# A change to a kernel

A Trainium2 kernel in Tile for eight cores. Each change is traced through the code before it is run; then its result is given, and at the end why.

## The inputs

From the reference program:

~~~python
kernel_name = 'mk_xattn_seq_d1_seqx_r2_fa052a'
~~~

The reference program's inputs, by name, type and shape, before any split over the cores:

~~~text
x: bfloat16 [16, 512, 640]
ctx_2048: bfloat16 [16, 512, 1024]
L0_xattn_to_q_w: bfloat16 [640, 640]
L0_xattn_to_k_w: bfloat16 [1024, 640]
L0_xattn_to_v_w: bfloat16 [1024, 640]
L0_xattn_to_k_object_w: bfloat16 [1024, 640]
L0_xattn_to_v_object_w: bfloat16 [1024, 640]
L0_xattn_to_k_others_w: bfloat16 [1024, 640]
L0_xattn_to_v_others_w: bfloat16 [1024, 640]
L0_xattn_to_k_ip_w: bfloat16 [1024, 640]
L0_xattn_to_v_ip_w: bfloat16 [1024, 640]
L0_xattn_to_out_w: bfloat16 [640, 640]
L0_xattn_to_out_b: bfloat16 [640]
~~~

## The kernel

This version passes the check below.

~~~python
from contextlib import ExitStack
import concourse.bass as bass
from concourse import mybir
from concourse.libnrt import (
    PhysicalAddress,
    get_dma_mask_from_physical,
    logical_to_physical_core_id,
)
from concourse.masks import make_identity
BF = mybir.dt.bfloat16
F32 = mybir.dt.float32
AF = mybir.ActivationFunctionType
ALU = mybir.AluOpType
AX = mybir.AxisListType
PFX = "L0_xattn_to_"
SCALE = 32.0 ** -0.5
GROUPS = [list(range(8))]
SEGS = [("txt", 0, 77), ("obj", 77, 81), ("oth", 81, 85), ("ip", 85, 512)]
WK = {"txt": PFX + "k_w", "obj": PFX + "k_object_w", "oth": PFX + "k_others_w", "ip": PFX + "k_ip_w"}
WV = {"txt": PFX + "v_w", "obj": PFX + "v_object_w", "oth": PFX + "v_others_w", "ip": PFX + "v_ip_w"}
def input_shard_spec():
    allc = ("core_a", "core_b", "hbm")
    return {"x": (allc, None, None), "ctx_2048": (allc, None, None)}
def send_to_rank0(tc, cc, sem, gather, src, slot_of, store):
    for arm in tc.SwitchCoreId([mybir.EngineType.Pool, mybir.EngineType.SP], n=256):
        rank = arm.logical % 8
        first = arm.logical - rank
        node = arm.node_id_4
        me = int(arm) % 128
        zero = logical_to_physical_core_id(first, node, trn_type="TRN2")
        if rank == 0:
            total = 0
            for r in range(1, 8):
                ps = logical_to_physical_core_id(first + r, node, trn_type="TRN2")
                total += bin(get_dma_mask_from_physical(ps, zero)).count("1")
            cc.wait_inc(sem, total, acquire=[gather])
            store()
        else:
            pa = PhysicalAddress.from_phys(zero, node_id=node)
            cc.remote_dma(
                slot_of(rank), src, remote_sem=sem, pid=pa.pnc, routing_id=pa.rid,
                dma_engine_mask=get_dma_mask_from_physical(me, zero),
            )
def plain_attention(tc, ins, emit_out):
    nc = tc.nc
    x, ctx = ins["x"], ins["ctx_2048"]
    with ExitStack() as st:
        cst = st.enter_context(tc.tile_pool(name="pl_c", bufs=1))
        wp = st.enter_context(tc.tile_pool(name="pl_w", bufs=2))
        io = st.enter_context(tc.tile_pool(name="pl_io", bufs=1))
        wk = st.enter_context(tc.tile_pool(name="pl_t", bufs=2))
        ps = st.enter_context(tc.tile_pool(name="pl_ps", bufs=2, space=bass.MemoryType.PSUM))
        ident = cst.tile([128, 128], BF, name="pl_ident")
        make_identity(nc, ident[:])
        wq = cst.tile([128, 5, 640], BF, name="pl_wq")
        nc.sync.dma_start(out=wq[:], in_=ins[PFX + "q_w"].rearrange("(k p) n -> p k n", p=128))
        wo = cst.tile([128, 5, 640], BF, name="pl_wo")
        nc.sync.dma_start(out=wo[:], in_=ins[PFX + "out_w"].rearrange("(k p) n -> p k n", p=128))
        bias = cst.tile([128, 640], BF, name="pl_bias")
        nc.sync.dma_start(out=bias[:], in_=ins[PFX + "out_b"][:].unsqueeze(0).to_broadcast([128, 640]))
        for b in range(2):
            xs = io.tile([128, 4, 640], BF, name="pl_xs")
            nc.sync.dma_start(out=xs[:], in_=x[b].rearrange("(t p) c -> p t c", p=128))
            cs = io.tile([128, 4, 1024], BF, name="pl_cs")
            nc.sync.dma_start(out=cs[:], in_=ctx[b].rearrange("(t p) c -> p t c", p=128))
            xT = io.tile([128, 5, 512], BF, name="pl_xT")
            cT = io.tile([128, 8, 512], BF, name="pl_cT")
            for dst, srct, n in ((xT, xs, 5), (cT, cs, 8)):
                for k in range(n):
                    for t in range(4):
                        pt = ps.tile([128, 128], BF, name="pl_tp")
                        nc.tensor.transpose(pt[:], srct[:, t, k * 128:(k + 1) * 128], ident[:])
                        nc.vector.tensor_copy(dst[:, k, t * 128:(t + 1) * 128], pt[:])
            QT = io.tile([128, 5, 512], BF, name="pl_QT")
            KT = io.tile([128, 5, 512], BF, name="pl_KT")
            for c in range(5):
                pq = ps.tile([128, 512], F32, name="pl_mm")
                for k in range(5):
                    nc.tensor.matmul(pq[:], wq[:, k, c * 128:(c + 1) * 128], xT[:, k, :], start=(k == 0), stop=(k == 4))
                nc.scalar.copy(QT[:, c, :], pq[:])
            V = io.tile([128, 4, 640], BF, name="pl_V")
            cTm = io.tile([128, 8, 4, 128], BF, name="pl_cTm")
            nc.vector.memset(cTm[:], 0.0)
            for si, (s, lo, hi) in enumerate(SEGS):
                h1 = min(hi, 128)
                nc.vector.tensor_copy(cTm[:, :, si, lo:h1], cT[:, :, lo:h1])
            for s, lo, hi in SEGS:
                w = wp.tile([128, 8, 640], BF, name="pl_wkv")
                nc.sync.dma_start(out=w[:], in_=ins[WK[s]].rearrange("(k p) n -> p k n", p=128))
                for c in range(5):
                    pk = ps.tile([128, 512], F32, name="pl_mm")
                    for k in range(8):
                        nc.tensor.matmul(pk[:, lo:hi], w[:, k, c * 128:(c + 1) * 128], cT[:, k, lo:hi], start=(k == 0), stop=(k == 7))
                    nc.scalar.copy(KT[:, c, lo:hi], pk[:, lo:hi])
            vacc = io.tile([128, 640], F32, name="pl_vacc")
            for si, (s, lo, hi) in enumerate(SEGS):
                w = wp.tile([128, 8, 640], BF, name="pl_wkv")
                nc.sync.dma_start(out=w[:], in_=ins[WV[s]].rearrange("(k p) n -> p k n", p=128))
                for t in range(4 if s == "ip" else 1):
                    for h0 in (0, 320):
                        pv = ps.tile([128, 512], F32, name="pl_mm")
                        for k in range(8):
                            lhs = cTm[:, k, si, :] if t == 0 else cT[:, k, t * 128:(t + 1) * 128]
                            nc.tensor.matmul(pv[:, :320], lhs, w[:, k, h0:h0 + 320], start=(k == 0), stop=(k == 7))
                        if t > 0:
                            nc.vector.tensor_copy(V[:, t, h0:h0 + 320], pv[:, :320])
                        elif si == 0:
                            nc.vector.tensor_copy(vacc[:, h0:h0 + 320], pv[:, :320])
                        elif si < 3:
                            nc.vector.tensor_tensor(vacc[:, h0:h0 + 320], pv[:, :320], vacc[:, h0:h0 + 320], ALU.add)
                        else:
                            nc.vector.tensor_tensor(V[:, 0, h0:h0 + 320], pv[:, :320], vacc[:, h0:h0 + 320], ALU.add)
            for qt in range(4):
                attn = wk.tile([128, 640], BF, name="pl_attn")
                for h in range(20):
                    g, r0 = h // 4, 32 * (h % 4)
                    s_ps = ps.tile([128, 512], F32, name="pl_mm")
                    nc.tensor.matmul(s_ps[:], QT[r0:r0 + 32, g, qt * 128:(qt + 1) * 128], KT[r0:r0 + 32, g, :], start=True, stop=True)
                    m = wk.tile([128, 4], F32, name="pl_m")
                    for si, (s, lo, hi) in enumerate(SEGS):
                        nc.vector.tensor_reduce(m[:, si:si + 1], s_ps[:, lo:hi], AX.X, ALU.max)
                    nm = wk.tile([128, 4], F32, name="pl_nm")
                    nc.vector.tensor_scalar(nm[:], m[:], -SCALE, None, ALU.mult)
                    l = wk.tile([128, 4], F32, name="pl_l")
                    p = wk.tile([128, 512], BF, name="pl_p")
                    for si, (s, lo, hi) in enumerate(SEGS):
                        nc.scalar.activation(p[:, lo:hi], s_ps[:, lo:hi], AF.Exp, bias=nm[:, si:si + 1], scale=SCALE, accum_out=l[:, si:si + 1])
                    rl = wk.tile([128, 4], F32, name="pl_rl")
                    nc.vector.reciprocal(rl[:], l[:])
                    pn = wk.tile([128, 512], BF, name="pl_pn")
                    for si, (s, lo, hi) in enumerate(SEGS):
                        nc.vector.tensor_scalar(pn[:, lo:hi], p[:, lo:hi], rl[:, si:si + 1], None, ALU.mult)
                    pt = ps.tile([128, 4, 128], BF, name="pl_tp")
                    for t in range(4):
                        nc.tensor.transpose(pt[:, t, :], pn[:, t * 128:(t + 1) * 128], ident[:])
                    pT = wk.tile([128, 4, 128], BF, name="pl_pT")
                    nc.vector.tensor_copy(pT[:], pt[:])
                    po = ps.tile([128, 32], F32, name="pl_po")
                    for t in range(4):
                        nc.tensor.matmul(po[:], pT[:, t, :], V[:, t, h * 32:(h + 1) * 32], start=(t == 0), stop=(t == 3))
                    nc.scalar.copy(attn[:, h * 32:(h + 1) * 32], po[:])
                pa = ps.tile([128, 5, 128], BF, name="pl_tp")
                for k in range(5):
                    nc.tensor.transpose(pa[:, k, :], attn[:, k * 128:(k + 1) * 128], ident[:])
                aT = wk.tile([128, 5, 128], BF, name="pl_aT")
                nc.vector.tensor_copy(aT[:], pa[:])
                ob = wk.tile([128, 640], BF, name="pl_ob", bufs=3)
                xb = wk.tile([128, 640], F32, name="pl_xb")
                nc.vector.tensor_tensor(xb[:], xs[:, qt, :], bias[:], ALU.add)
                for h0 in (0, 320):
                    pj = ps.tile([128, 512], F32, name="pl_mm")
                    for k in range(5):
                        nc.tensor.matmul(pj[:, :320], aT[:, k, :], wo[:, k, h0:h0 + 320], start=(k == 0), stop=(k == 4))
                    nc.vector.tensor_tensor(ob[:, h0:h0 + 320], pj[:, :320], xb[:, h0:h0 + 320], ALU.add)
                emit_out(b, qt, ob)
def kernel(tc, ins, outs):
    nc = tc.nc
    out = outs[0].rearrange("b s c -> (b s) c")
    gather = nc.dram_tensor("gather", [8, 8, 128, 640], BF)
    with tc.collective(replica_groups=GROUPS, shared_outs=[gather[:]], sems=8) as cc:
        cc.wait_entry_barrier(synchronizes=[gather[:]])
        def emit_out(b, qt, ob):
            n = b * 4 + qt
            nc.sync.dma_start(out=out[n * 128:(n + 1) * 128, :], in_=ob[:])
            send_to_rank0(tc, cc, cc.sems[n], gather[:, n], ob[:], lambda r: gather[r, n],
                          lambda: nc.sync.dma_start(
                              out=out.rearrange("(r n p) c -> r n p c", r=8, n=8)[1:8, n], in_=gather[1:8, n]))
        plain_attention(tc, ins, emit_out)
~~~

## The check

Each version is built for the chip and then run in the instruction-level simulator with its race detector on. The run must end, and the outputs must be finite and agree with the reference within bounds. A version can fail by a data race, a semaphore race, a deadlock, NaN or inf, wrong values, a read of memory that it has not written, or a refusal by the build. The simulator fills memory that was never written with NaN and refuses most reads of bytes that still belong to an earlier tile. Tile gives a tile its slot at its first write; tiles of one tag take their slots in the order in which the code first writes them, while other ready work may be reordered; a deadlock over slots is found when the kernel is built.

## Change 1, to the kernel above

~~~diff
--- before.py
+++ after.py
@@ -153,6 +153,255 @@
                         nc.tensor.matmul(pj[:, :320], aT[:, k, :], wo[:, k, h0:h0 + 320], start=(k == 0), stop=(k == 4))
                     nc.vector.tensor_tensor(ob[:, h0:h0 + 320], pj[:, :320], xb[:, h0:h0 + 320], ALU.add)
                 emit_out(b, qt, ob)
+Q_W, OUT_W, OUT_B = PFX + "q_w", PFX + "out_w", PFX + "out_b"
+KSEG = ["txt", "obj", "oth"]
+def fast_attention(tc, ins, emit_out):
+    nc = tc.nc
+    x, ctx = ins["x"], ins["ctx_2048"]
+    st = ExitStack()
+    cst = st.enter_context(tc.tile_pool(name="c", bufs=1))
+    big = st.enter_context(tc.tile_pool(name="big", bufs=6))
+    r_p = st.enter_context(tc.tile_pool(name="r", bufs=78))
+    t_p = st.enter_context(tc.tile_pool(name="t", bufs=3))
+    o_p = st.enter_context(tc.tile_pool(name="o", bufs=2))
+    s_ps = st.enter_context(tc.tile_pool(name="sps", bufs=5, space=bass.MemoryType.PSUM))
+    m_ps = st.enter_context(tc.tile_pool(name="mps", bufs=3, space=bass.MemoryType.PSUM))
+    def row():
+        return r_p.tile([128, 512], BF, name="R")
+    def big_tile(shape=(128, 8, 640)):
+        return big.tile(list(shape), BF, name="big")
+    rl_all = cst.tile([128, 8, 20, 4], F32, name="rl_all")
+    xn = [cst.tile([128, 4, 640], BF, name=f"xn{b}") for b in range(2)]
+    wq = cst.tile([128, 5, 640], BF, name="wq")
+    bias = cst.tile([128, 640], BF, name="bias")
+    def load_x(eng, b):
+        for h in range(2):
+            eng.dma_start(out=xn[b][:, 2 * h:2 * h + 2], in_=x[b, 256 * h:256 * h + 256].rearrange("(t p) c -> p t c", p=128))
+    def load_ctx(eng, dst, b):
+        v = ctx[b].rearrange("(qb qi) (cb r) -> cb qi qb r", qi=32, cb=4)
+        for cb in range(4):
+            eng.dma_start(out=dst[32 * cb:32 * cb + 32], in_=v[cb])
+    def load_w(eng, name):
+        w = big_tile()
+        v = ins[name].rearrange("(cb t ci) n -> cb ci t n", cb=4, t=8)
+        for cb in range(4):
+            eng.dma_start(out=w[32 * cb:32 * cb + 32], in_=v[cb])
+        return w
+    load_x(nc.sync, 0)
+    nc.scalar.dma_start(out=wq[:], in_=ins[Q_W].rearrange("(t p) n -> p t n", p=128))
+    cs = [big_tile((128, 16, 256)), None]
+    load_ctx(nc.sync, cs[0], 0)
+    wkip = load_w(nc.sync, WK["ip"])
+    wvip = load_w(nc.sync, WV["ip"])
+    cs[1] = big_tile((128, 16, 256))
+    load_ctx(nc.sync, cs[1], 1)
+    load_x(nc.sync, 1)
+    wk = {s: load_w(nc.sync, WK[s]) for s in KSEG}
+    wv = {s: load_w(nc.sync, WV[s]) for s in KSEG}
+    wo = big_tile((128, 5, 640))
+    nc.sync.dma_start(out=wo[:], in_=ins[OUT_W].rearrange("(t p) n -> p t n", p=128))
+    nc.sync.dma_start(out=bias[:], in_=ins[OUT_B][:].unsqueeze(0).to_broadcast([128, 640]))
+    ident = cst.tile([128, 128], BF, name="ident")
+    make_identity(nc, ident[:])
+    rem = cst.tile([128, 8, 86], BF, name="rem")
+    txt = cst.tile([128, 8, 154], BF, name="txt")
+    sml = cst.tile([128, 8, 96], BF, name="sml")
+    oo = cst.tile([128, 8, 16], BF, name="oo")
+    vip = [cst.tile([128, 3, 20, 33], BF, name=f"vip{b}") for b in range(2)]
+    vmix = [cst.tile([128, 4, 20, 33], BF, name=f"vmix{b}") for b in range(2)]
+    srem = cst.tile([128, 20, 33], BF, name="srem")
+    stxt = cst.tile([128, 20, 33], BF, name="stxt")
+    ssml = cst.tile([128, 20, 33], BF, name="ssml")
+    nc.gpsimd.memset(sml[:], 0.0)
+    cT = [[], []]
+    for b in range(2):
+        for t in range(8):
+            c = row()
+            nc.vector.transpose(c[:].rearrange("p (a c) -> p a c", c=32), cs[b][:, :, t * 32:(t + 1) * 32])
+            cT[b].append(c)
+            nc.gpsimd.tensor_copy(txt[:, t, b * 77:(b + 1) * 77], c[:, 0:77])
+            nc.gpsimd.tensor_copy(oo[:, t, :].rearrange("p (s b n) -> p s b n", s=2, b=2)[:, :, b, :], c[:, 77:85].rearrange("p (s n) -> p s n", s=2))
+            nc.gpsimd.tensor_copy(rem[:, t, b * 43:(b + 1) * 43], c[:, 469:512])
+    nc.gpsimd.tensor_copy(sml[:, :, 0:26], txt[:, :, 128:154])
+    nc.gpsimd.tensor_copy(sml[:, :, 32:40], oo[:, :, 0:8])
+    nc.gpsimd.tensor_copy(sml[:, :, 64:72], oo[:, :, 8:16])
+    for v in vmix:
+        nc.gpsimd.memset(v[:], 0.0)
+    for v in vip:
+        nc.gpsimd.memset(v[:, :, :, 32:33], 1.0)
+    for v in (srem, stxt, ssml):
+        nc.gpsimd.memset(v[:, :, 32:33], 1.0)
+    xT, QT, KT = {}, {}, {}
+    def evac(eng, out, in_):
+        (eng.copy if eng is nc.scalar else eng.tensor_copy)(out, in_)
+    def x_transpose(b, k, eng):
+        ps = m_ps.tile([128, 512], BF, name="mm")
+        for t in range(4):
+            nc.tensor.transpose(ps[:, t * 128:(t + 1) * 128], xn[b][:, t, k * 128:(k + 1) * 128], ident[:])
+        xT[b, k] = row()
+        evac(eng, xT[b, k][:], ps[:])
+    def q_proj(b, ct, eng):
+        ps = m_ps.tile([128, 512], F32, name="mm")
+        for k in range(5):
+            nc.tensor.matmul(ps[:], wq[:, k, ct * 128:(ct + 1) * 128], xT[b, k][:], start=(k == 0), stop=(k == 4))
+        QT[b, ct] = row()
+        evac(eng, QT[b, ct][:], ps[:])
+    def k_tile(b, ct):
+        if (b, ct) not in KT:
+            KT[b, ct] = row()
+        return KT[b, ct]
+    def k_ip(b, ct, eng):
+        ps = m_ps.tile([128, 512], F32, name="mm")
+        for k in range(8):
+            nc.tensor.matmul(ps[:, :427], wkip[:, k, ct * 128:(ct + 1) * 128], cT[b][k][:, 85:512], start=(k == 0), stop=(k == 7))
+        evac(eng, k_tile(b, ct)[:, :427], ps[:, :427])
+    def k_small(ct):
+        ps = m_ps.tile([128, 512], F32, name="mm")
+        v = ps[:, :170].rearrange("p (b n) -> p b n", b=2)
+        for s, lo, n, src in (("txt", 0, 77, txt[:, :, :]), ("obj", 77, 4, oo[:, :, 0:8]), ("oth", 81, 4, oo[:, :, 8:16])):
+            for k in range(8):
+                nc.tensor.matmul(v[:, :, lo:lo + n], wk[s][:, k, ct * 128:(ct + 1) * 128], src[:, k, :].rearrange("p (b n) -> p b n", b=2), start=(k == 0), stop=(k == 7))
+        for b in range(2):
+            nc.vector.tensor_copy(k_tile(b, ct)[:, 427:512], v[:, b, :])
+    def v_block(lhs, w, m, dst, h0):
+        ps = m_ps.tile([128, 512], F32, name="mm")
+        for k in range(8):
+            nc.tensor.matmul(ps[:m, :320], lhs(k), w[:, k, h0:h0 + 320], start=(k == 0), stop=(k == 7))
+        nc.vector.tensor_copy(dst[:m, h0 // 32:h0 // 32 + 10, 0:32], ps[:m, :320].rearrange("p (h d) -> p h d", d=32))
+    def v_small(h0):
+        ps = m_ps.tile([128, 512], F32, name="mm")
+        for k in range(8):
+            for j, s in enumerate(KSEG):
+                nc.tensor.matmul(ps[32 * j:32 * j + 32, :320], sml[:, k, 32 * j:32 * j + 32], wv[s][:, k, h0:h0 + 320], start=(k == 0), stop=(k == 7), tile_position=(0, 32 * j))
+        nc.vector.tensor_copy(ssml[:96, h0 // 32:h0 // 32 + 10, 0:32], ps[:96, :320].rearrange("p (h d) -> p h d", d=32))
+    def v_moves():
+        for b in range(2):
+            nc.sync.dma_start(out=vmix[b][0:43, 0], in_=srem[b * 43:(b + 1) * 43])
+        nc.sync.dma_start(out=vmix[0][43:120, 1], in_=stxt[0:77])
+        nc.sync.dma_start(out=vmix[1][43:94, 1], in_=stxt[77:128])
+        nc.sync.dma_start(out=vmix[1][94:120, 1], in_=ssml[0:26])
+        for b in range(2):
+            nc.sync.dma_start(out=vmix[b][120:124, 2], in_=ssml[32 + 4 * b:36 + 4 * b])
+            nc.sync.dma_start(out=vmix[b][124:128, 3], in_=ssml[64 + 4 * b:68 + 4 * b])
+    P = {}
+    def burst(b, qh, g, pair):
+        tiles = [s_ps.tile([128, 2, 256], F32, name="s") for _ in range(4)]
+        qs = slice(qh * 256, qh * 256 + 256)
+        for i in range(2):
+            kt = 2 * pair + i
+            for j in range(4):
+                r = slice(32 * j, 32 * j + 32)
+                nc.tensor.matmul(tiles[j][:, i, :], KT[b, g][r, kt * 128:(kt + 1) * 128], QT[b, g][r, qs], start=True, stop=True)
+        for j in range(4):
+            p = row()
+            nc.scalar.activation(p[:].rearrange("p (a c) -> p a c", a=2), tiles[j][:], AF.Exp, scale=SCALE)
+            P[b, qh, g, pair, j] = p
+    attn = {}
+    def pv(b, g, qt):
+        if g == 0:
+            attn[b, qt] = o_p.tile([128, 640], BF, name="attn", bufs=4)
+        t = t_p.tile([128, 4, 4, 32], BF, name="t")
+        n = b * 4 + qt
+        qh, q0 = qt // 2, (qt % 2) * 128
+        for u in range(2):
+            ps = m_ps.tile([128, 512], F32, name="mm")
+            o = ps[:, :264].rearrange("p (h s d) -> p h s d", h=2, s=4)
+            for i in range(2):
+                j = 2 * u + i
+                h = 4 * g + j
+                def lhs(kt):
+                    a = (kt % 2) * 256 + q0
+                    return P[b, qh, g, kt // 2, j][:, a:a + 128]
+                nc.tensor.matmul(o[:, i], lhs(3), vmix[b][:, :, h, :], start=True, stop=False)
+                for kt in range(3):
+                    nc.tensor.matmul(o[:, i, 0, :], lhs(kt), vip[b][:, kt, h, :], start=False, stop=(kt == 2))
+            rl = rl_all[:, n, 4 * g + 2 * u:4 * g + 2 * u + 2, :]
+            nc.vector.reciprocal(rl, o[:, :, :, 32])
+            nc.vector.tensor_tensor(t[:, 2 * u:2 * u + 2], o[:, :, :, 0:32], rl.unsqueeze(3).to_broadcast([128, 2, 4, 32]), ALU.mult)
+        t2 = t_p.tile([128, 4, 2, 32], BF, name="t2")
+        nc.vector.tensor_tensor(t2[:], t[:, :, 0:2, :], t[:, :, 2:4, :], ALU.add)
+        nc.vector.tensor_tensor(attn[b, qt][:, g * 128:(g + 1) * 128].rearrange("p (h d) -> p h d", d=32), t2[:, :, 0, :], t2[:, :, 1, :], ALU.add)
+    def out_proj(b, qt):
+        xb = o_p.tile([128, 640], F32, name="xb")
+        nc.gpsimd.tensor_tensor(xb[:], xn[b][:, qt, :], bias[:], ALU.add)
+        pt = m_ps.tile([128, 5, 128], BF, name="mm")
+        for k in range(5):
+            nc.tensor.transpose(pt[:, k, :], attn[b, qt][:, k * 128:(k + 1) * 128], ident[:])
+        aT = o_p.tile([128, 5, 128], BF, name="aT")
+        nc.vector.tensor_copy(aT[:], pt[:])
+        ob = o_p.tile([128, 640], BF, name="ob", bufs=3)
+        for h0 in (0, 320):
+            ps = m_ps.tile([128, 512], F32, name="mm")
+            for k in range(5):
+                nc.tensor.matmul(ps[:, :320], aT[:, k, :], wo[:, k, h0:h0 + 320], start=(k == 0), stop=(k == 4))
+            nc.vector.tensor_tensor(ob[:, h0:h0 + 320], ps[:, :320], xb[:, h0:h0 + 320], ALU.add)
+        emit_out(b, qt, ob)
+    bursts = [(0, 0, g, 0) for g in range(5)] + [(0, 0, g, 1) for g in range(5)]
+    bursts += [(b, qh, g, pair) for b, qh in ((0, 1), (1, 0), (1, 1)) for g in range(5) for pair in range(2)]
+    items = []
+    def add(cost, first, last, fn, *a):
+        items.append((cost, first, last, fn, a))
+    def vip_items(b):
+        for t in range(3):
+            for h0 in (0, 320):
+                add(1.32, 0, 99, v_block, lambda k, t=t: cT[b][k][:, 85 + t * 128:213 + t * 128], wvip, 128, vip[b][:, t], h0)
+    for ct in range(1, 5):
+        add(1.8, 0, ct, k_ip, 0, ct, nc.vector)
+    vip_items(0)
+    for k in range(5):
+        add(.35, 0, 99, x_transpose, 1, k, nc.vector)
+    for ct in range(5):
+        add(1.35, 0, 99, q_proj, 1, ct, nc.vector)
+    for ct in range(5):
+        add(1.1, 3, 5 + ct, k_small, ct)
+    for h0 in (0, 320):
+        add(1.32, 0, 99, v_block, lambda k: rem[:, k, :], wvip, 86, srem, h0)
+    for ct in range(5):
+        add(1.8, 3, 20 + 2 * ct, k_ip, 1, ct, nc.vector)
+    for h0 in (0, 320):
+        add(1.32, 0, 99, v_block, lambda k: txt[:, k, 0:128], wv["txt"], 128, stxt, h0)
+    for h0 in (0, 320):
+        add(1.4, 0, 99, v_small, h0)
+    add(0, 0, 99, v_moves)
+    vip_items(1)
+    for b in range(2):
+        for qh in range(2):
+            for g in range(5):
+                last = bursts.index((b, qh, g, 1))
+                for qt in (2 * qh, 2 * qh + 1):
+                    add(.58, last + 1, 99, pv, b, g, qt)
+                    if g == 4:
+                        add(2.0, last + 1, 99, out_proj, b, qt)
+    with tc.manual_schedule(engines={mybir.EngineType.PE}):
+        for k in range(5):
+            x_transpose(0, k, nc.scalar)
+        for ct in range(5):
+            q_proj(0, ct, nc.scalar)
+        k_ip(0, 0, nc.scalar)
+        left = list(items)
+        total = sum(i[0] for i in left) - 8
+        done = 0.0
+        for n, bu in enumerate(bursts):
+            rest = []
+            for it in left:
+                if it[2] <= n:
+                    it[3](*it[4])
+                    done += it[0]
+                else:
+                    rest.append(it)
+            left = rest
+            burst(*bu)
+            goal = total * (n + 1) / 40 + min(n + 1, 39 - n, 10) * 1.0
+            while left and done + left[0][0] / 2 <= goal:
+                pick = next((i for i, it in enumerate(left) if it[1] <= n), None)
+                if pick is None:
+                    break
+                it = left.pop(pick)
+                it[3](*it[4])
+                done += it[0]
+        for it in left:
+            it[3](*it[4])
+    return rl_all, st
 def kernel(tc, ins, outs):
     nc = tc.nc
     out = outs[0].rearrange("b s c -> (b s) c")
@@ -165,4 +414,5 @@
             send_to_rank0(tc, cc, cc.sems[n], gather[:, n], ob[:], lambda r: gather[r, n],
                           lambda: nc.sync.dma_start(
                               out=out.rearrange("(r n p) c -> r n p c", r=8, n=8)[1:8, n], in_=gather[1:8, n]))
-        plain_attention(tc, ins, emit_out)
+        rl_all, st = fast_attention(tc, ins, emit_out)
+        st.close()
~~~

### Trace

1. Hunks in order.
- Hunk 1a adds `fast_attention`'s pools: `c`, `big` (6 slots), `r` (78 slots, tag `R`), `t`, `o`, `sps` (5 banks) and `mps` (3 banks).
- Hunk 1b adds the loads of x, context and weights.
- Hunk 1c adds the context transposes and the staging tiles `txt`, `oo`, `rem`, `sml`, `vip`, `vmix`.
- Hunk 1d adds the projection helpers and `v_moves`.
- Hunk 1e adds `burst`, `pv` and `out_proj`.
- Hunk 1f adds the `items` list and the loop under `tc.manual_schedule(engines={mybir.EngineType.PE})`.
- Hunk 2 calls the new function and then `st.close()`.

2. Space, in bytes per partition.
- Pool `c`: 2560 + 10240 + 6400 + 1280 + 256 + 1376 + 2464 + 1536 + 256 + 7920 + 10560 + 3960 = 48808.
- Pool `big`: 6 × 10240 = 61440. Pool `r`: 78 × 1024 = 79872.
- Pool `t`: 3 × (1024 + 512) = 4608. Pool `o`: 5120 + 5120 + 2560 + 3840 = 16640.
- The total is 211368. The Trainium skill's SBUF page gives about 208 KiB usable, which is about 212,800, so the sum fits with about 1,400 bytes spare, before any padding. PSUM uses 5 + 3 = 8 banks, which is exactly all of it.

3. Do the context transposes agree with the weight layout? `load_ctx` puts qi on partitions within block cb. The 32×32 transposes give `c[32cb+ri, 32qb+qi]` = ctx[32qb+qi, 256cb+32t+ri]. `load_w` uses `"(cb t ci) n -> cb ci t n"`, so the weight on that partition is channel 256cb+32t+ci. The contraction matches.

4. Do the key order and value order agree? KT columns 0:427 are tokens 85..511, 427:504 text, 504:508 object, 508:512 others. Tile kt=3 therefore holds 43 ip, 77 text, 4 and 4 keys. `v_moves` fills `vmix` rows 0:43, 43:120, 120:124 and 124:128 in segments 0..3. Batch 1 text comes from `stxt[77:128]` (51 rows) and `ssml[0:26]`. The ones column travels with the moved rows and the rest of `vmix` is zero, so the sums per segment are right.

5. Accumulation flags. In `pv` the i=0 group ends before i=1 issues `start=True` in that bank, so the cleared bits belong to a finished sum. In `v_small` the three interleaved groups lie in different 32-partition quadrants, and the PSUM page says such groups in one bank are independent. In `burst` each row tile j writes its own bank `tiles[j]`, so no two row tiles meet in a bank.

6. `big` slots. First writes run cs0, wkip, wvip, cs1, wk txt, wk obj, then wk oth, wv txt, wv obj, wv oth, wo. Slots come from a free pool: wk oth follows cs0's transposes and wv txt follows cs1's. The last three can take the wk slots after `k_small`, which stands before `v_small` in `items`. No cycle arises here.

7. Row slots are the next question. A burst writes four `row()` tiles, one `activation` per j. A P tile is last read by `pv`, for both query tiles of its half. Can the 78 slots carry every P tile written before the first `pv`? That depends on when the loop emits the first `pv`.

8. Costs ahead of the first `pv` in `items`: 7.2 (k_ip 0) + 7.92 (vip 0) + 1.75 + 6.75 + 5.5 (k_small) + 2.64 (rem) + 9.0 (k_ip 1) + 2.64 + 2.8 + 0 + 7.92 (vip 1) = 54.12. The 40 `pv` cost 23.2 and the 8 `out_proj` cost 16, so the sum is 93.32 and `total` is 85.32. The pick is the first eligible item in list order; the earlier items have `first` of 0 or 3, so after burst 3 none is skipped and no `pv` overtakes them.

9. Run the goal.
- n=0: 2.133 + 1 = 3.13, so two `k_ip` are emitted (done 3.6).
- n=2: 6.40 + 3 = 9.40, so the last `k_ip` and two `vip` blocks are emitted (done 9.84).
- n=9: 21.33 + 10 = 31.33, around `k_small` and rem.
- n=19: 42.66 + 10 = 52.66, still inside `vip_items(1)`.
- n=20: 44.79 + 10 = 54.79; `vip_items(1)` ends at 54.12 and one `pv` follows (54.41 ≤ 54.79), then 54.70 + .29 stops.

So the PE order holds bursts 0..20 before the first `pv`, and that `pv` covers only qt=0, g=0. Its tiles still wait for qt=1.

10. Rows wanted by then: 21 × 4 = 84 P tiles, none released, against `bufs=78`. Bursts 0..19 alone want 80. Other rows are live as well: the eight cT of batch 1 until `vip_items(1)`, five QT and five KT of batch 1, and those of batch 0 still to be used. `k_small` allocates KT of both batches through `k_tile(b, ct)`.

11. Where does it stop? After burst 14 the demand is 60 P + 8 + 5 + 5 + 6 (QT and KT of batch 0 for g = 2 partly used, 3, 4) = 84, already above 78. So around burst 13 or 14 an `activation` finds no slot for `p`.

12. Can anything free a slot from there? Batch 0's remaining QT and KT wait for bursts up to 19. cT of batch 1 waits for items emitted up to n=20. P waits for `pv` after burst 20. Each stands later in the PE order. The blocked `activation` holds its `sps` bank; with five banks and four per burst, the next burst's matmuls soon lack a bank and the PE stream stops. Even if all non-P rows came free, burst 19's last two exps would lack slots and burst 20 could obtain only three banks.

13. Could the scheduler hoist `pv` ahead of the blocked burst? The loop sits in `tc.manual_schedule(engines={mybir.EngineType.PE})`, whose name and argument fix the PE order as written; its body is left out. With that order the cycle is: exp waits for a row, the row for `pv`, `pv` for a burst, the burst for a score bank, the bank for the exp.

14. Remaining places. `emit_out` and the gather are unchanged. `out_proj` adds on GpSimd from SBUF only, which is legal. `st.close()` comes after all tracing. Exp without a maximum depends on score sizes, which the printed lines do not give.

15. Weighing. Layouts, flags, weight slots and space hold up. The row pool does not: 84 tiles are required before the first `pv`, with 78 slots and a pinned PE order. This is met while slots are assigned, before any value is computed. The forecast is a slot deadlock found at the build; the main doubt is whether the PE order is really pinned.

Verdict before the run: it deadlocks (chance of passing: 12 in 100).

### Result

The version deadlocked.

~~~text
concourse.bass_interp.DeadlockException: Deadlock detected!
Tile xb_2615 (needed by I-2616, InstTensorTensor from kernel.py::326) is waiting for a slot of tag 'xb' (without tag= or offset=, a tile's tag is its name) of pool 'o' (bufs=2); all of that tag's slots are held by xb_1623, xb_1984.
Tile R_1022 (needed by I-1023, InstActivation from kernel.py::297) is waiting for a slot of tag 'R' (without tag= or offset=, a tile's tag is its name) of pool 'r' (bufs=78); all of that tag's slots are held by R_1018, R_1020, R_239, R_244, R_249, R_254, R_259, R_264, R_269, R_274, R_348, R_356, R_364, R_389, R_391, R_393, R_395, R_417, R_431, R_433, R_435, R_437, R_448, R_462, R_464, R_466, R_468, R_479, R_513, R_515, R_517, R_519, R_553, R_555, R_557, R_559, R_621, R_635, R_637, R_639, R_641, R_670, R_698, R_712, R_714, R_716, R_718, R_726, R_754, R_768, R_770, R_772, R_774, R_782, R_790, R_ [cut]
Tile s_1049 (needed by I-1053, InstMatmult from kernel.py::294) is waiting for a slot of tag 's' (without tag= or offset=, a tile's tag is its name) of pool 'sps' (bufs=5); all of that tag's slots are held by s_1008, s_1009, s_1046, s_1047, s_1048.
If the tiles on a line above must be live at the same time, raise bufs= for their tag or give some of them another tag.
Core 0, ins I-1025, InstActivation from kernel.py::297 deadlocked waiting for instruction I-1023, InstActivation from kernel.py::297 to start in instruction I-1025
Core 0, ins I-1054, InstMatmult from kernel.py::294 deadlocked waiting for instruction I-1053, InstMatmult from kernel.py::294 to start in instruction I-1054
Core 0, ins I-1055, InstMatmult from kernel.py::294 deadlocked waiting for instruction I-1054, InstMatmult from kernel.py::294 to start in instruction I-1055
Core 0, ins I-1059, InstActivation from kernel.py::297 deadlocked waiting for instruction I-1054, InstMatmult from kernel.py::294 to complete in instruction I-1059
[cut]
~~~

## Trying a fix

Steps 8 to 12 found this: `R_1022`, wanted by the exp of I-1023, finds tag `R`'s 78 slots held; score tile `s_1049` then lacks one of 5. The first `pv` must come earlier; step 2's spare of about 1,400 bytes allows no adequate pool increase.

~~~diff
--- before.py
+++ after.py
@@ -349,14 +349,8 @@
         add(1.8, 0, ct, k_ip, 0, ct, nc.vector)
     vip_items(0)
-    for k in range(5):
-        add(.35, 0, 99, x_transpose, 1, k, nc.vector)
-    for ct in range(5):
-        add(1.35, 0, 99, q_proj, 1, ct, nc.vector)
     for ct in range(5):
         add(1.1, 3, 5 + ct, k_small, ct)
     for h0 in (0, 320):
         add(1.32, 0, 99, v_block, lambda k: rem[:, k, :], wvip, 86, srem, h0)
-    for ct in range(5):
-        add(1.8, 3, 20 + 2 * ct, k_ip, 1, ct, nc.vector)
     for h0 in (0, 320):
         add(1.32, 0, 99, v_block, lambda k: txt[:, k, 0:128], wv["txt"], 128, stxt, h0)
@@ -364,6 +358,13 @@
         add(1.4, 0, 99, v_small, h0)
     add(0, 0, 99, v_moves)
-    vip_items(1)
     for b in range(2):
+        if b == 1:
+            for k in range(5):
+                add(.35, 0, 20, x_transpose, 1, k, nc.vector)
+            for ct in range(5):
+                add(1.35, 0, 20 + 2 * ct, q_proj, 1, ct, nc.vector)
+            for ct in range(5):
+                add(1.8, 3, 20 + 2 * ct, k_ip, 1, ct, nc.vector)
+            vip_items(1)
         for qh in range(2):
             for g in range(5):
~~~

Only 28.70 of cost now precedes batch 0's `pv`, so five are emitted after burst 9, where about 63 rows are live: 40 P, 8 cT, 10 QT and KT of batch 0, 5 KT of batch 1. Batch 1 peaks near 58. Deadlines of 20 and `20 + 2 * ct` put its projections before their bursts. `k_small` still precedes `v_small`, so the `big` slots turn over. The risk left is a race or a wrong value that the deadlock hid. Chance of passing: 85 in 100.

The patched version passed the check.

The run confirms that the reordered `items` remove the deadlock and that nothing it hid fails the check; the patched version was not run on a chip. The patch cures the fault for the check, with `bufs=78` and the pinned PE order kept. It delays batch 1's transposes and projections as filler: by the loop's counts they started after burst 4, and now start after burst 14, still between batch 0's bursts. The moves of `x_transpose`, `q_proj`, `k_ip` and `vip_items(1)` were tested together, so none is proven necessary alone. The printed row counts hold; they were recounted, not measured.

## Why change 1 failed

The rule comes from the message: a tile waits until a slot of its tag is free. Under a pinned order, the live rows up to a burst must therefore fit the 78 slots without help from any `pv` that stands behind a burst held up for a score bank. Before the change, `plain_attention` pinned no order and used each head's probabilities before tracing the next head, so two slots of that tag sufficed.

On a chip. The build stops while the instructions are being ordered, so no program exists and nothing reaches a chip.

The trace in hindsight. Steps 8 to 12 decided it. Recounted: the 54.12 prefix, `total` 85.32, the goals 3.13, 9.40, 31.33, 52.66 and 54.79, the 84 `P` tiles, the 84 rows after burst 14 and the 211368 bytes all hold.

One clause is false: step 10 says that `k_small` allocates `KT` of both batches, but batch 0's tiles already exist by then, made in `k_ip` through `k_tile`, so `k_small` adds only batch 1's; no count changes.

Step 11's "around burst 13 or 14" can be narrowed. After burst 12 the rows are 52 + 8 + 5 + 5 + 8 = 78. Burst 13 frees two and its first two exps take them, so its third exp is likely the one that stops.

Step 13 rested on the name of `tc.manual_schedule`, whose body is left out; the deadlock fits a pinned order. Step 14's doubt about exp without a maximum was left open by the failing build; the patched version keeps that exp and passed, so the check's inputs do not upset it. The `xb` line of the message is likely a consequence, since no line of `xb` was patched and the check then passed. The runs showed no second fault.

To carry over. When a change fixes an engine's issue order and fills a slot pool ahead of its consumer, run the order-making loop by hand and count all live rows of that tag at each burst, up to the first release and after it, since the count can peak again. Then check that the releasing item needs nothing held behind the blocked write.
